# A change to a kernel

A Trainium2 kernel in raw Bass. Each change is traced through the code before it is run; then its result is given, and at the end why.

## The inputs

The reference program's inputs, by name, type and shape:

~~~text
x: float32 [32, 128, 1024]
ctx_4096: float32 [32, 128, 1024]
L0_xattn_Wq: float32 [128, 128]
L0_xattn_bq: float32 [128]
L0_xattn_Wk: float32 [128, 128]
L0_xattn_bk: float32 [128]
L0_xattn_Wv: float32 [128, 128]
L0_xattn_bv: float32 [128]
L0_xattn_Wo: float32 [128, 128]
L0_xattn_bo: float32 [128]
L0_xattn_gn_w: float32 [128]
L0_xattn_gn_b: float32 [128]
L1_xattn_Wq: float32 [1024, 1024]
L1_xattn_Aq: float32 [1024, 16]
L1_xattn_Bq: float32 [16, 1024]
L1_xattn_Wk: float32 [1024, 256]
L1_xattn_Ak: float32 [1024, 16]
L1_xattn_Bk: float32 [16, 256]
L1_xattn_Wv: float32 [1024, 256]
L1_xattn_Av: float32 [1024, 16]
L1_xattn_Bv: float32 [16, 256]
L1_xattn_Wo: float32 [1024, 1024]
L1_xattn_Ao: float32 [1024, 16]
L1_xattn_Bo: float32 [16, 1024]
~~~

## The kernel

This version passes the check below. Parts that the changes do not touch are left out, as marked.

~~~python
from contextlib import ExitStack
import concourse.bass as bass
from concourse import mybir
F32 = mybir.dt.float32
F32R = mybir.dt.float32r
BF16 = mybir.dt.bfloat16
ALU = mybir.AluOpType
ACT = mybir.ActivationFunctionType
AX_X = mybir.AxisListType.X
P = 128
BANK = 512
DMA = 16
def xattn_two_layers(nc, x, ctx_4096, Wq0, bq0, Wk0, bk0, Wv0, bv0, Wo0, bo0, gn_w, gn_b,
                     Wq, Aq, Bq, Wk, Ak, Bk, Wv, Av, Bv, Wo, Ao, Bo, out):
    B, E, L = x.shape
    HID = Wq.shape[1]
    KV = Wk.shape[1]
    R = Aq.shape[1]
    NC = HID // P
# ... lines 20 to 24 left out
    GQ = P // HD
    NQ = NKV // GQ
# ... lines 27 to 29 left out
    GB = 4
# ... lines 31 to 38 left out
    assert E == P and HALF == BANK and 2 * KV == BANK and GQ * P == BANK and L == HID
    with ExitStack() as ctx:
# ... lines 41 to 58 left out
        wo_dram = scratch("wo_dram", (4, P, GROUP, BANK))
        ident = sb("ident", [P, P])
# ... lines 61 to 77 left out
        w_raw = [sb(f"w_raw{i}", [P, BANK]) for i in range(2)]
        lora_cols = {"kv": 2 * KV, "q": HID, "o": HID}
        lora_aT = {m: sb(f"lora_aT_{m}", [P, HID], F32R) for m in ("kv", "o")}
        lora_b = {m: sb(f"lora_b_{m}", [P, lora_cols[m]], F32R) for m in ("kv", "o")}
        lora_a, lora_a3, lora_b3 = {}, {}, {}
        def lora_raw(m):
            lora_a[m] = sb(f"lora_a_{m}", [P, NC, 2 * R])
            lora_a3[m] = sb(f"lora_a3_{m}", [P, NC, P])
            lora_b3[m] = sb(f"lora_b3_{m}", [P, lora_cols[m]])
        ones_avg = sb("ones_avg", [P, P])
        w0T = sb("w0T", [P, 3, P])
        wv0 = sb("wv0", [P, P])
        bias_rows = sb("bias_rows", [1, 2, P])
        ones_row = sb("ones_row", [1, P])
        bqk = sb("bqk", [P, 2, P])
# ... lines 93 to 99 left out
        gram = sb("gram", [P, P])
# ... lines 101 to 113 left out
        lora_aT["q"] = sb("lora_aT_q", [P, HID], F32R)
        lora_b["q"] = sb("lora_b_q", [P, HID], F32R)
# ... lines 116 to 118 left out
        w0_raw = sb("w0_raw", [P, 3, P])
        for m in ("kv", "q"):
            lora_raw(m)
        assert at[0] <= shared
        SCORE_ROWS, STACK_ROWS, LSE_ROWS = slice(0, 3 * HD), slice(0, 3 * HD + 2), slice(3 * HD, 3 * HD + 2)
        BOTH_ROWS, THIRD_ROWS = slice(0, 2 * HD), slice(2 * HD, 3 * HD)
        PIECE = 2 * GROUP * BANK * 4
# ... lines 126 to 133 left out
        probT = sb("probT", [P, PROBS, BANK])
        c_sb = sb("c_sb", [P, 4, BANK])
# ... lines 136 to 150 left out
        def tile_at(name, place, dtype=F32):
            at[0] = place
            return sb(name, [P, GROUP, BANK], dtype)
# ... lines 154 to 165 left out
        s2_sb = sb("s2_sb", [P, BANK])
        h_blk = [sb(f"h_blk{i}", [P, BANK]) for i in range(2)]
# ... lines 168 to 170 left out
        h_blk += [sb(f"h_blk{i}", [P, BANK]) for i in (2, 3)]
        banks = [ctx.enter_context(nc.psum_tensor(f"bank{i}", [P, 2 * BANK], F32)) for i in range(4)]
        def bank(i):
            return banks[i // 2][:, i % 2 * BANK:(i % 2 + 1) * BANK]
        def f32(ap):
            return ap.bitcast(F32)
        wqT0, wkT0, woT0 = (w0T[:, i, :] for i in range(3))
        S = {n: ctx.enter_context(nc.semaphore(n)) for n in (
            "const", "y_in0", "y_in1", "x_in0", "x_in1", "w_raw0", "w_raw1", "w0_in", "cols_in", "lora_in_kv", "lora_in_q", "lora_in_o",
            "wkv_in0", "wkv_in1", "lora_stack_kv", "lora_stack_q", "lora_stack_o", "lora_b_hi", "lora_b_lo", "lora_turn", "lora_hi", "lora_aT",
            "w0_turn", "bias_spread", "w0T", "bqk", "bq_scaled", "score_bias",
            "prep_mm", "prep_merged", "prep_hi", "wkv_lo_pool", "wkv_lo_dve", "prep_lo",
            "wo_out0", "wo_out1",
            "yT_mm", "yT_hi", "yT_lo", "ysum", "gram_mm", "gram_m", "gram_h", "gram_turn", "gram", "t1_mm", "t1", "sbq",
# ... lines 185 to 187 left out
            "kv", "kv_keys", "kT_mm", "kT_hi", "kT", "h_out0", "h_out1", "kv_out0", "kv_out1", "stack_ones",
# ... lines 189 to 195 left out
        CONST = {n: i + 1 for i, n in enumerate((
            "zero_kv", "ident_zero", "mask_zero", "ident", "above", "mask", "ones", "avg", "zero_q", "zero_o"))}
        units = [("kv", c, 0) for c in range(NC)]
        units += [("q", c, half) for c in range(NC) for half in range(2)]
        units += [("o", *of) for c in range(GROUP) for of in ((c, 0), (c, 1), (c + GROUP, 1), (c + GROUP, 0))]
        N_UNITS = len(units)
        FIRST_Q, FIRST_O = NC, NC + 2 * NC
# ... lines 203 to 214 stand in the diff
            if n < FIRST_O:
                return DMA * ((n - FIRST_Q) // 2 + 1)
            return DMA * NC + DMA * GQ * ((n - FIRST_O) // 2 + 1)
        def raw_piece(n):
            return wkv_raw[:, units[n][1], :] if n < FIRST_Q else w_raw[raw_of(n)][:]
        def prep_parts(n):
            m, c, half = units[n]
            raw = raw_piece(n)
            if m == "kv":
# ... lines 224 to 228 left out
            return DMA * ((n - FIRST_O) // 2 + 1)
        factors = {"kv": ((Ak, 0, Bk, 0), (Av, R, Bv, KV)), "q": ((Aq, 0, Bq, 0),), "o": ((Ao, 0, Bo, 0),)}
        LORA_IN = {"kv": 8 * DMA, "q": 4 * DMA, "o": 11 * DMA}
        LORA_AT = {"kv": 0, "q": 2, "o": 4}
        small_uses = [(("lora", m, h), "lora_aT", LORA_AT[m] + h + 1) for m in ("kv",) for h in range(2)]
        small_uses += [(("prep", n), "prep_merged", n + 1) for n in range(NC)]
        for b in range(1, B):
# ... lines 236 to 244 stand in the diff
        for i, key in enumerate(("t1", "gram", "n1", "s", None, "mix")):
            if key:
                small[key, 0] = bank(4 + i % 2)
# ... lines 248 to 253 stand in the diff
        END = QUERY_SLOTS + STEP * PAIRS
        PRODUCT_SLOTS = {i: (m, part) for m, both in enumerate(((0, 1), (2, 3), (4, 5), (7, 8), (9, 10), (11, 12), (13, 15)))
                         for part, i in enumerate(both)}
        AHEAD = 19
        FIRST_SCORES, LAST_TURN, LAST_EARLY = 24, QUERY_SLOTS - 4 * NC, QUERY_SLOTS - AHEAD - 5
        def step_of(w):
            return divmod(w - QUERY_SLOTS, STEP)
# ... lines 261 to 310 left out
        def score_half(n):
            group, of = divmod(n // GQ, GB * NQ)
            q, b = divmod(of, GB)
            return NQ * (GB * group + b) + q
        def score_bank(n):
            return bank(5 + n % 3 if score_slot[n] < LAST_EARLY else 6 + n % 2)
# ... lines 317 to 323 left out
        def again_bank(n):
            return bank(4 + n % 2)
        def out_bank(pair, m):
            if pair == PAIRS - 1 and m > 2:
                return bank(m + 1)
            return bank(2 if m in (0, 4) else (m in (2, 5)) ^ (pair % 2))
# ... lines 330 to 380 left out
        def log_columns(chunk):
            first = LOG_GROUPS[chunk][0] % GB * GB * NQ
            return slice(first, first + GB * NQ * len(LOG_GROUPS[chunk]))
# ... lines 384 to 387 left out
        def turned(i):
            return bank(turn_bank(i)).rearrange("p (c n) -> p c n", c=GROUP)
# ... lines 390 to 393 left out
        def tensor_program(pe):
            def small_bank(*key):
                if key in small_freed:
                    name, count = small_freed[key]
                    pe.wait_ge(S[name], count)
                return small[key]
            def turn_y(b):
                if b >= B:
                    return
                pe.wait_ge(S[f"y_in{b % 2}"], DMA * (b // 2 + 1))
                if b:
                    pe.wait_ge(S["yT_lo"], 2 * b)
                else:
                    pe.wait_ge(S["const"], CONST["ident"])
                for c in range(NC):
# ... lines 409 to 428 stand in the diff
            def turn_layer0():
                pe.wait_ge(S["w0_in"], 6 * DMA)
                pe.wait_ge(S["const"], CONST["ones"])
# ... lines 432 to 437 stand in the diff
            def gram_products(b):
                if b:
                    pe.wait_ge(S["gram_m"], b)
# ... lines 441 to 446 stand in the diff
                    m = pe.matmul(bank(3)[:, 0:2 * P], yT[b % 2][:, c, 0, :], yT[b % 2][:, c, :, :],
                                  start=c == 0, stop=c == NC - 1)
                m.then_inc(S["gram_mm"], 1)
            def kv_products(b, chunks):
                for c in chunks:
                    if c == 0 and b:
                        pe.wait_ge(S["kv"], b)
                    if b == 0:
                        pe.wait_ge(S["yT_lo"], c // 4 + 1)
                        pe.wait_ge(S["wkv_lo_dve" if c % 2 else "wkv_lo_pool"], c // 2 + 1)
                    for part, w in ((0, wkv_hi), (0, wkv_lo), (1, wkv_hi)):
                        first = c == 0 and part == 0 and w is wkv_hi
                        m = pe.matmul(bank(2), yT[b % 2][:, c, part, :], w[:, c, :], start=first,
                                      stop=c == NC - 1 and part == 1)
                    if c == NC - 1:
# ... lines 462 to 469 stand in the diff
                ps = small_bank("st1", b)
                pe.wait_ge(S["const"], CONST["avg"])
                pe.wait_ge(S["st"], b + 1)
                pe.matmul(ps[:, 0:1], ones_avg[:], st, start=True, stop=True).then_inc(S["st1_mm"], 1)
            def var_product(b):
                ps = small_bank("st2", b)
                pe.wait_ge(S["st2"], b + 1)
                pe.matmul(ps[:, 0:1], ones_avg[:], st2, start=True, stop=True).then_inc(S["st2_mm"], 1)
            def t1_product(b):
                ps = small_bank("t1", b)
                pe.wait_ge(S["w0T"], 1)
                pe.wait_ge(S["gram"], b + 1)
                pe.matmul(ps[:, 0:P], gram[:], wkT0, start=True, stop=True).then_inc(S["t1_mm"], 1)
            def score_product(b):
                ps = small_bank("s", b)
                pe.wait_ge(S["t1"], b + 1)
                pe.matmul(ps[:, 0:P], wqT0, t1[:], start=True, stop=False)
                pe.wait_ge(S["sbq"], b + 1)
                pe.matmul(ps[:, 0:P], s_bq[:], wkT0, start=False, stop=True).then_inc(S["s_mm"], 1)
            def n1_product(b):
                ps = small_bank("n1", b)
                pe.wait_ge(S["att"], b + 1)
                pe.matmul(ps[:, 0:P], att[:], woT0, start=True, stop=True).then_inc(S["n1_mm"], 1)
            def mix_product(b):
                ps = small_bank("mix", b)
# ... lines 495 to 497 left out
                pe.matmul(ps[:, 0:P], wv0[:], n1[:], start=True, stop=True)
                pe.matmul(ps[:, P:P + 1], n1[:], bv_col, start=True, stop=True).then_inc(S["mix_mm"], 1)
            def turn_k(b):
                ps = small_bank("kT", b)
                pe.wait_ge(S["kv_keys"], b + 1)
                for c in range(KV // P):
                    m = pe.transpose(ps[:, c * P:(c + 1) * P], kv_sb[b % 2][:, c * P:(c + 1) * P], ident[:])
                m.then_inc(S["kT_mm"], 1)
            def mixed_x(b):
                pe.wait_ge(S["bqk"], 1)
# ... lines 508 to 511 left out
                for part, xs in ((0, x_hi), (0, x_lo), (1, x_hi)):
                    for half in range(2):
                        m = pe.matmul(bank(4 + half), mix_split[:, part, :], xs[:, half * BANK:(half + 1) * BANK],
                                      start=part == 0 and xs is x_hi, stop=part == 1)
                m.then_inc(S["mx_mm"], 1)
            def turn_h(i):
# ... lines 518 to 522 left out
                elif turn_bank(i) == 3:
                    pe.wait_ge(S["gram_m"], B)
                    pe.wait_ge(S["gram_h"], B)
                else:
                    pe.wait_ge(S["kv"], B)
                pe.wait_ge(S[f"h_in{b % 2}"], DMA * (b // 2 + 1))
                for c in range(GROUP):
                    m = pe.transpose(bank(turn_bank(i))[:, c * P:(c + 1) * P],
                                     h_in[b % 2][:, (GROUP * half + c) * P:(GROUP * half + c + 1) * P], ident[:])
                m.then_inc(S["hT_mm"], 1)
            def project_first(w):
# ... lines 534 to 540 left out
                for c in range(quarter % 2 * GROUP, quarter % 2 * GROUP + GROUP):
                    for part, of in ((0, 0), (1, 0), (0, 1)):
                        m = pe.matmul(bank(u)[:, 2 * both * P:2 * (both + 1) * P], wq[:, u, part, c, :], hT[1][:, both, of, c, :],
                                      start=c == 0 and part == 0 and of == 0, stop=c == NC - 1 and of == 1)
                if both and quarter % 2:
                    m.then_inc(S["q_mm"], 1)
            def project_q(w):
# ... lines 548 to 552 left out
                for c in (2 * quarter, 2 * quarter + 1):
                    for part, of in ((0, 0), (1, 0), (0, 1)):
                        m = pe.matmul(bank(u % 2).rearrange("p (a n) -> p a n", a=2), wq[:, block, part, c, :],
                                      hT[(group + 1) % 2][:, :, of, c, :],
                                      start=c == 0 and part == 0 and of == 0, stop=c == NC - 1 and of == 1)
                if quarter == 3:
                    m.then_inc(S["q_mm"], 1)
            def project_o(pair, m, part):
# ... lines 561 to 591 left out
                for c in (2 * part, 2 * part + 1):
                    for of, w in ((0, 0), (0, 1), (1, 0)):
                        mm = pe.matmul(out_bank(pair, m), op[m][:, of, c, :], wo[m][w][:, c, :],
                                       start=c == 0 and of == 0 and w == 0, stop=c == GROUP - 1 and of == 1)
# ... lines 596 to 614 left out
            def turn_log(chunk):
# ... lines 616 to 624 left out
                for i in range(len(LOG_GROUPS[chunk])):
                    first = columns.start + i * GB * NQ
                    m = pe.transpose(bank(3)[:, i * P:(i + 1) * P],
                                     maxes[:, first:first + GB * NQ, :, :].rearrange("p h g j -> p (h g j)"), ident[:])
# ... lines 629 to 644 left out
            def context(k, w):
                pe.wait_ge(S[f"v_in{k % 2}"], DMA * (k // 2 + 1))
                if k:
                    pe.wait_ge(S["c"], k)
                pe.wait_ge(S["lse_lo"], sum(slot + LOG_ROWS <= w for slot in log_slot.values()))
                pe.wait_ge(S["st_exp"], GQ * (k + 1))
                for g in range(GQ):
                    m = pe.matmul(bank(3)[g * HD:(g + 1) * HD, :], v_in[:, k % 2, g, :],
# ... lines 653 to 666 stand in the diff
            score_product(0)
            kv_products(0, (1,))
            prep_product(5)
            turn_y(1)
            kv_products(0, (2,))
            prep_product(6)
            n1_product(0)
            kv_products(0, (3,))
            prep_product(7)
# ... lines 676 to 678 left out
            mixed_x(0)
            kv_products(0, (7,))
            for b in range(1, B):
                gram_products(b)
                last = b == B - 1
                kv_products(b, (0,))
                turn_gram(b)
# ... lines 686 to 703 stand in the diff
                kv_products(b, (6,))
                mix_product(b)
                if last:
# ... lines 707 to 714 stand in the diff
                    turn_h(3)
                mixed_x(b)
            turn_k(B - 1)
            for w in range(END):
                if w in score_at:
                    scores(score_at[w])
                if w < 4:
# ... lines 722 to 734 left out
                if w == 2:
                    var_product(B - 1)
                if w in context_at:
                    context(context_at[w], w)
                for n in again_at.get(w, ()):
                    scores_again(n)
                chunk = log_chunk(w, LOG_TURN)
# ... lines 742 to 751 stand in the diff
            def round_yT(b, half):
                if b >= B:
                    return
                if b >= 2 and half == 0:
                    act.wait_ge(S["kv_mm"], b - 1)
                    act.wait_ge(S["gram_mm"], b - 1)
                act.wait_ge(S["yT_mm"], 2 * b + half + 1)
                act.copy(yT_half(b, half, 0), bank(half).rearrange("p (c n) -> p c n", c=4)).then_inc(S["yT_hi"], 1)
# ... lines 760 to 766 stand in the diff
                act.wait_ge(S["prep_merged"], n + 1)
                act.copy(hi, raw).then_inc(S["prep_hi"], 1)
            def out_hi(m, half):
                of = slice(2 * half, 2 * half + 2)
                if half == 0:
                    if m in (0, 1, 5):
                        act.wait_ge(S[f"wo_in{(0, 3, 0, 0, 0, 2)[m]}"], DMA)
# ... lines 774 to 776 left out
                act.copy(wo[m][0][:, of, :], wo_raw[m][:, of, :]).then_inc(S["wo_hi"], 1)
            def begin_gram(b):
                if b:
                    act.wait_ge(S["gram_turn"], b)
                    act.wait_ge(S["gram_h"], b)
                act.wait_ge(S["gram_mm"], b + 1)
                act.copy(gram_mixed[:], bank(3)[:, P:2 * P]).then_inc(S["gram_m"], 1)
            def turn_layer0():
                act.wait_ge(S["w0_turn"], 1)
                act.copy(w0T[:].rearrange("p a b -> p (a b)"), bank(4)[:, 0:3 * P]).then_inc(S["w0T"], 1)
                act.wait_ge(S["bias_spread"], 1)
                act.copy(bqk[:].rearrange("p a b -> p (a b)"), bank(5)[:, 0:2 * P]).then_inc(S["bqk"], 1)
            def split_x(b):
# ... lines 790 to 792 left out
                act.copy(x_hi[:], x_in[b % 2][:]).then_inc(S["x_hi"], 1)
            def sum_y(b):
# ... lines 795 to 799 left out
                act.activation(lora_aT["kv"][:] if b else x_hi[:], y_in[b % 2][:], ACT.Copy,
                               accum_out=y_sum[:, b % 2:b % 2 + 1]).then_inc(S["ysum"], 1)
            def scale_bias(b):
                if b:
                    act.wait_ge(S["s_mm"], b)
                act.wait_ge(S["ysum"], b + 1)
                act.activation(s_bq[:], bqk[:, 0, :], ACT.Copy, scale=y_sum[:, b % 2:b % 2 + 1]).then_inc(S["sbq"], 1)
            def round_mix(b):
                act.wait_ge(S["mix"], b + 1)
                act.copy(mix_split[:, 0, :], mix[:]).then_inc(S["mix_hi"], 1)
# ... lines 810 to 813 left out
            def evacuate_n1(b):
# ... lines 815 to 817 left out
                act.copy(n1[:], small["n1", b][:, 0:P]).then_inc(S["n1"], 1)
# ... lines 819 to 823 left out
            def evacuate_kv(b):
# ... lines 825 to 827 left out
                act.copy(kv_sb[b % 2][:, 0:KV].rearrange("p (q d g) -> p q d g", q=NQ, d=HD),
                         bank(2)[:, 0:KV].rearrange("p (q g d) -> p q d g", q=NQ, g=GQ)).then_inc(S["kv_keys"], 1)
                act.copy(kv_sb[b % 2][:, KV:2 * KV], bank(2)[:, KV:2 * KV]).then_inc(S["kv"], 1)
            def evacuate_kT(b):
# ... lines 832 to 834 left out
                act.copy(kT_sb[b % 2][:, :, 0, :], small["kT", b][:, 0:KV].rearrange("p (q t) -> p q t", q=NQ)).then_inc(S["kT_hi"], 1)
            def round_hT(i):
# ... lines 837 to 840 left out
                act.copy(hT_tile(i)[0], turned(i)).then_inc(S["hT_hi"], 1)
# ... lines 842 to 865 left out
            def evacuate_context(k):
# ... lines 867 to 870 left out
                    act.wait_ge(S["op_lo"], PRODUCTS * (k // 4 - 1) + (5, 6, 4, 7)[k % 4])
                    if k % 4 == 2:
                        act.wait_ge(S["o"], READS * (k // 4 - 1) + 3)
                act.wait_ge(S["pv_mm"], k + 1)
                act.copy(c_sb[:, k % 4, :], bank(3)).then_inc(S["c"], 1)
            def keep_product(pair):
                act.wait_ge(S["op_lo"], PRODUCTS * pair + 4)
# ... lines 878 to 907 stand in the diff
            evacuate_kv(0)
            for b in range(1, B):
                last = b == B - 1
                if b == 1:
                    begin_gram(b)
                    split_x(b)
                else:
# ... lines 915 to 920 stand in the diff
                softmax0(b)
                if last:
# ... lines 923 to 928 stand in the diff
                round_mix(b)
                if last:
# ... lines 931 to 941 stand in the diff
                    round_hT(3)
            evacuate_kT(B - 1)
            for w in range(END + 1):
                for n in again_at.get(w - 1, ()):
                    probabilities(n)
                if w - 1 in context_at:
# ... lines 948 to 953 left out
                if w == 4:
                    write_h(B - 1)
                for part in WO_UPPER.get(w, ()):
                    out_hi(*part)
                if w in log_at:
                    logarithms(log_at[w])
# ... lines 960 to 974 stand in the diff
                    return
                dve.wait_ge(S["yT_hi"], 2 * b + half + 1)
                dve.tensor_tensor(yT_half(b, half, 1), bank(half).rearrange("p (c n) -> p c n", c=4),
                                  f32(yT_half(b, half, 0)), ALU.subtract).then_inc(S["yT_lo"], 1)
            def prep_merge(n):
                raw = raw_piece(n)
                if n < FIRST_Q:
                    if n % (NC // 2) == 0:
                        dve.wait_ge(S[f"wkv_in{n // (NC // 2)}"], 2 * DMA)
                else:
                    dve.wait_ge(S[f"w_raw{raw_of(n)}"], raw_in(n))
                dve.wait_ge(S["prep_mm"], n + 1)
                dve.scalar_tensor_tensor(raw, small["prep", n], LORA_SCALE, raw, ALU.mult, ALU.add).then_inc(S["prep_merged"], 1)
            def begin_gram(b):
                if b:
                    dve.wait_ge(S["t1_mm"], b)
                dve.wait_ge(S["gram_m"], b + 1)
                dve.tensor_tensor(gram[:], bank(3)[:, 0:P], gram_mixed[:], ALU.add).then_inc(S["gram_h"], 1)
            def finish_gram(b):
                dve.wait_ge(S["gram_h"], b + 1)
                dve.wait_ge(S["gram_turn"], b + 1)
                dve.tensor_tensor(gram[:], small["gram", b][:, 0:P], gram[:], ALU.add).then_inc(S["gram"], 1)
            def evacuate_t1(b):
                dve.wait_ge(S["ysum"], b + 1)
                dve.wait_ge(S["t1_mm"], b + 1)
                dve.scalar_tensor_tensor(t1[:], bqk[:, 1, :], y_sum[:, b % 2:b % 2 + 1], small["t1", b][:, 0:P],
                                         ALU.mult, ALU.add).then_inc(S["t1"], 1)
            def partition_stats(b):
                dve.wait_ge(S["xbias"], b + 1)
                dve.wait_ge(S["mx_mm"], b + 1)
                for half in range(2):
                    dve.bn_stats(bn[:, half, :], bank(4 + half)).then_inc(S["bn"], 1)
# ... lines 1007 to 1010 left out
            def deviation(b):
                mean = small["st1", b][:, 0:1]
                dve.wait_ge(S["st1_mm"], b + 1)
                dve.tensor_tensor(dev, st, mean, ALU.subtract).then_inc(S["dev"], 1)
                dve.tensor_tensor(nm, xbias, mean, ALU.subtract).then_inc(S["nm"], 1)
                dve.wait_ge(S["dev"], b + 1)
                dve.tensor_scalar(st2, dev, dev, mv[:, 1:2], ALU.mult, ALU.add).then_inc(S["st2"], 1)
            def norm_factors(b):
# ... lines 1019 to 1021 left out
                dve.tensor_scalar(ve, small["st2", b][:, 0:1], EPS, None, ALU.add).then_inc(S["ve"], 1)
# ... lines 1023 to 1028 left out
            def softmax0_begin(b):
# ... lines 1030 to 1034 left out
                dve.scalar_tensor_tensor(att[:], small["s", b][:, 0:P], SCORE0, score_bias[:],
# ... lines 1036 to 1045 left out
            def add_mix(b):
                ps = small["mix", b]
                dve.wait_ge(S["mix_mm"], b + 1)
                dve.tensor_tensor(mix[:], ps[:, 0:P], ident[:], ALU.add).then_inc(S["mix"], 1)
                dve.tensor_tensor(xbias, ps[:, P:P + 1], bo_col, ALU.add).then_inc(S["xbias"], 1)
            def rest_mix(b):
                dve.wait_ge(S["mix_hi"], b + 1)
                dve.tensor_tensor(mix_split[:, 1, :], mix[:], f32(mix_split[:, 0, :]), ALU.subtract).then_inc(S["mix_lo"], 1)
            def split_hT(i):
# ... lines 1055 to 1064 left out
                dve.tensor_tensor(lo, turned(i), f32(hi), ALU.subtract).then_inc(S["hT_lo"], 1)
            def rest_kT(b):
                dve.wait_ge(S["kT_hi"], b + 1)
                dve.tensor_tensor(kT_sb[b % 2][:, :, 1, :], small["kT", b][:, 0:KV].rearrange("p (q t) -> p q t", q=NQ),
                                  f32(kT_sb[b % 2][:, :, 0, :]), ALU.subtract).then_inc(S["kT"], 1)
            def split_q(u):
                pair, of = divmod(u, 2)
                hi, lo = (q_part[pair % 2][:, part, :, of, :] for part in range(2))
                made = bank(u % 2).rearrange("p (b n) -> p b n", b=GB)
# ... lines 1074 to 1078 left out
                if pair >= 2 and of == 0:
# ... lines 1080 to 1083 left out
                dve.tensor_tensor(lo, made, f32(hi), ALU.subtract).then_inc(S["q_lo"], 1)
# ... lines 1085 to 1103 left out
            def log_split(chunk):
# ... lines 1105 to 1107 left out
                rows = bank(3)[:, 0:groups * P].rearrange("p (a n) -> p a n", a=groups)
# ... lines 1109 to 1115 left out
                dve.tensor_tensor(lo.bitcast(F32R), rows, hi, ALU.subtract).then_inc(S["lse_lo"], 1)
            def out_lo(m, half):
                of = slice(2 * half, 2 * half + 2)
# ... lines 1119 to 1121 left out
                dve.tensor_tensor(wo[m][1][:, of, :], wo_raw[m][:, of, :], f32(wo[m][0][:, of, :]),
                                  ALU.subtract).then_inc(S["wo_lo"], 1)
            def split_op(pair, m):
# ... lines 1125 to 1140 left out
                dve.tensor_tensor(op_part(m, 1), tile, f32(op_part(m, 0)), ALU.subtract).then_inc(S["op_lo"], 1)
            def combine(pair, which):
                a11, a12, a21, a22 = (c_sb[:, i, :] for i in range(4))
                if which == 1:
                    dve.wait_ge(S["c"], 4 * pair + 4)
                    dve.wait_ge(S["op_lo"], PRODUCTS * pair + 1)
                    dve.tensor_tensor(a11, a11, a21, ALU.subtract).then_inc(S["comb"], 1)
                elif which == 2:
# ... lines 1149 to 1153 left out
                    dve.tensor_tensor(s2_sb[:], a22, a11, ALU.subtract).then_inc(S["comb"], 1)
# ... lines 1155 to 1157 left out
                else:
                    dve.wait_ge(S["op_lo"], PRODUCTS * pair + 2)
                    dve.wait_ge(S["comb"], 4 * pair + 3)
                    dve.tensor_tensor(a12, a12, s2_sb[:], ALU.subtract).then_inc(S["comb"], 1)
# ... lines 1162 to 1205 left out
            dve.wait_ge(S["lora_in_kv"], LORA_IN["kv"])
            for q in range(3):
                dve.tensor_scalar(lora_a3["kv"][:, :, 32 * q:32 * q + 2 * R], lora_a["kv"][:, :, 0:2 * R], 1.0, None,
                                  ALU.mult).then_inc(S["lora_stack_kv"], 1)
            dve.tensor_scalar(lora_b["kv"][:], lora_b3["kv"][:], 1.0, None, ALU.mult).then_inc(S["lora_stack_kv"], 1)
            dve.wait_ge(S["lora_stack_kv"], 4)
            dve.tensor_tensor(lora_b["kv"][64:96, :], lora_b3["kv"][64:96, :], f32(lora_b["kv"][64:96, :]),
                              ALU.subtract).then_inc(S["lora_stack_kv"], 1)
            def prep_lower(n):
                raw, hi, lo = prep_parts(n)
# ... lines 1216 to 1222 stand in the diff
            begin_gram(0)
            prep_merge(2)
            finish_gram(0)
# ... lines 1226 to 1251 stand in the diff
                finish_gram(b)
# ... lines 1253 to 1267 stand in the diff
                if last:
                    split_hT(1)
                add_mix(b)
                rest_mix(b)
# ... lines 1272 to 1279 stand in the diff
                    split_hT(3)
            rest_kT(B - 1)
            partition_stats(B - 1)
            for w in range(END + 1):
                if w in score_at:
                    maxima(score_at[w])
                if w - 1 in turn_at:
# ... lines 1287 to 1332 left out
        def gpsimd_program(pool):
            pool.memset(lora_b3["kv"][:], 0.0)
            pool.memset(lora_a3["kv"][:], 0.0).then_inc(S["const"], 1)
            pool.memset(ident[:], 0.0).then_inc(S["const"], 1)
            pool.memset(score_bias[:], 0.0).then_inc(S["const"], 1)
            pool.wait_ge(S["const"], CONST["ident_zero"])
            pool.affine_select(out=ident[:], in_=ident[:], compare_op=ALU.not_equal, fill=1.0, base=0,
# ... lines 1340 to 1350 left out
            for m in ("q", "o"):
                pool.memset(lora_b3[m][:], 0.0)
                pool.memset(lora_a3[m][:], 0.0).then_inc(S["const"], 1)
            def prep_rest(n):
                raw, hi, lo = prep_parts(n)
                pool.wait_ge(S["prep_hi"], n + 1)
                pool.tensor_tensor(lo, raw, f32(hi), ALU.subtract).then_inc(S["wkv_lo_pool" if n < FIRST_Q else "prep_lo"], 1)
            def out_sum(made, a, b):
                for c in range(GROUP):
                    done = pool.tensor_tensor(made[:, c, :], a[:, c, :], b[:, c, :], ALU.subtract)
# ... lines 1361 to 1380 left out
            def stack_lora(m):
                stack = S[f"lora_stack_{m}"]
                pool.wait_ge(S["const"], CONST[f"zero_{m}"])
                pool.wait_ge(S[f"lora_in_{m}"], LORA_IN[m])
                for q in range(3):
                    pool.tensor_scalar(lora_a3[m][:, :, 32 * q:32 * q + R], lora_a[m][:, :, 0:R], 1.0, None,
                                       ALU.mult).then_inc(stack, 1)
            def lower_x(b):
                pool.wait_ge(S["x_hi"], b + 1)
                pool.tensor_tensor(x_lo[:], x_in[b % 2][:], f32(x_hi[:]), ALU.subtract).then_inc(S["x_lo"], 1)
# ... lines 1391 to 1395 left out
            stack_lora("q")
            for b in range(1, B):
                lower_x(b)
                if units_of(b - 1) and units_of(b - 1)[-1] < FIRST_O:
                    prep_rest(units_of(b - 1)[-1])
                power(b - 1)
                if b == 1:
                    stack_lora("o")
                for n in units_of(b)[:-1]:
# ... lines 1405 to 1411 left out
        def sync_program(sp):
# ... lines 1413 to 1423 left out
            def load_lora_b(m):
                sp.wait_ge(S["const"], CONST[f"zero_{m}"])
                for a, first, b, col in factors[m]:
                    for q in range(3):
                        sp.dma_start(lora_b3[m][32 * q + first:32 * q + first + R, col:col + b.shape[1]],
                                     b).then_inc(S[f"lora_in_{m}"], DMA)
            def load_y(b):
                if b >= B:
                    return
                if b >= 2:
                    sp.wait_ge(S["yT_mm"], 2 * (b - 1))
                    sp.wait_ge(S["ysum"], b - 1)
                sp.dma_start(y_in[b % 2][:], ctx_4096[b]).then_inc(S[f"y_in{b % 2}"], DMA)
# ... lines 1437 to 1443 left out
            def load_raw(n):
# ... lines 1445 to 1447 left out
                of = slice(half * BANK, (half + 1) * BANK)
                i = raw_of(n)
                if FIRST_Q + 2 <= n < FIRST_O + 2:
                    sp.wait_ge(S["prep_lo"], n - 2 - FIRST_Q + 1)
                elif n >= FIRST_O + 2:
                    sp.wait_ge(S[f"wo_out{i}"], raw_out(n - 2))
                if m == "q":
                    sp.dma_start(w_raw[i][:], Wq[c * P:(c + 1) * P, of]).then_inc(S[f"w_raw{i}"], DMA)
                else:
                    rows = Wo.rearrange("(q g j d) n -> q j g d n", q=NQ, g=GQ, j=GROUP)[c // GROUP, c % GROUP]
                    for g in range(GQ):
                        sp.dma_start(w_raw[i][g * HD:(g + 1) * HD, :], rows[g, :, of]).then_inc(S[f"w_raw{i}"], DMA)
# ... lines 1460 to 1471 left out
            def write_kv(b):
                sp.wait_ge(S["kv"], b + 1)
# ... lines 1474 to 1482 left out
            def put_q(pair):
                group, of = divmod(pair, NC // 2)
                q, j = divmod(2 * of, GROUP)
# ... lines 1486 to 1533 left out
            def load_rows(k):
                group, of = divmod(k, GB * NQ)
# ... lines 1536 to 1540 left out
                sp.dma_start(f32(again_stack(k)[LSE_ROWS, :, :, :]).rearrange("a g j n -> a (g j) n"),
                             lse_dram[group, of * HEADS:(of + 1) * HEADS].rearrange("r a n -> a r n")).then_inc(
# ... lines 1543 to 1560 left out
            def block_of(pair, i):
                return 2 * pair + i // 2, slice((0, 1, 1, 0)[i] * BANK, ((0, 1, 1, 0)[i] + 1) * BANK)
            def load_block(pair, i):
                if pair >= PAIRS:
                    return
                b, of = block_of(pair, i)
# ... lines 1567 to 1570 left out
                sp.dma_start(h_blk[i][:], h_dram[b][:, of]).then_inc(S[f"h_blk{i}"], DMA)
            def write_block(pair, i):
                b, of = block_of(pair, i)
                sp.wait_ge(S["o"], READS * pair + BLOCK_DONE[i])
                sp.dma_start(out[b][:, of], h_blk[i][:]).then_inc(S[f"out{i}"], DMA)
            load_lora_a("kv")
            load_lora_b("kv")
            for i in range(2):
                chunks = slice(i * NC // 2, (i + 1) * NC // 2)
                sp.dma_start(wkv_raw[:, chunks, 0:KV],
# ... lines 1581 to 1590 stand in the diff
            load_raw(FIRST_Q + 1)
            load_lora_a("o")
            load_lora_b("o")
            for b in range(B):
                load_y(b + 2)
                load_x(b + 1)
                if b == B - 3:
# ... lines 1598 to 1600 left out
                if b and units_of(b - 1):
                    finish_unit(units_of(b - 1)[-1])
# ... lines 1603 to 1609 left out
                for n in units_of(b)[:-1]:
# ... lines 1611 to 1702 left out
~~~

## The check

Each version is built for the chip and then run in the instruction-level simulator with its race detector on. The run must end, and the outputs must be finite and agree with the reference within bounds. A version can fail by a data race, a semaphore race, a deadlock, NaN or inf, wrong values, a read of memory that it has not written, or a refusal by the build. The simulator fills memory that was never written with NaN and refuses most reads of bytes that still belong to an earlier tile.

## Change 1, to the kernel above

~~~diff
--- before.py
+++ after.py
@@ -203,12 +203,12 @@
         def units_of(b):
             if b < 2:
                 return ()
-            if b < 4:
+            if b < 5:
                 return (FIRST_Q + b - 2,)
-            if b < 6:
-                return (FIRST_Q + 2 * b - 6, FIRST_Q + 2 * b - 5)
+            if b < 7:
+                return (FIRST_Q + 2 * b - 7, FIRST_Q + 2 * b - 6)
             return (FIRST_Q + b,)
-        STACKED = {1: "q", 2: "o"}
+        STACKED = {1: "q", 3: "o"}
         def raw_of(n):
             return (n - FIRST_Q) % 2
         def raw_in(n):
@@ -236,9 +236,6 @@
             small_uses += [(("gram", b), "gram", b + 1), (("st1", b - 1), "nm", b), (("t1", b), "t1", b + 1),
                            (("st2", b - 1), "ve", b), (("s", b), "s_sb", b + 1), (("n1", b), "n1", b + 1),
                            (("mix", b), "xbias", b + 1), (("kT", b - 1), "kT", b)]
-            if b in STACKED:
-                m = STACKED[b]
-                small_uses += [(("lora", m, h), "lora_aT", LORA_AT[m] + h + 1) for h in range(2)]
             small_uses += [(("prep", n), "prep_merged", n + 1) for n in units_of(b)[-1:]]
         small_uses += [(("kT", B - 1), "kT", B), (("st1", B - 1), "nm", B), (("st2", B - 1), "ve", B)]
         small = {key: bank(6 + i % 2) for i, (key, _, _) in enumerate(small_uses)}
@@ -248,6 +245,9 @@
         for b in range(B):
             for n in units_of(b)[:-1]:
                 small["prep", n] = bank(3)
+        for m in ("q", "o"):
+            for half in range(2):
+                small["lora", m, half] = bank(3)
         small_freed = {key: small_uses[i - 2][1:] for i, (key, _, _) in enumerate(small_uses) if i >= 2}
         QUERY_SLOTS = 4 * NC * NG
         STEP = 16
@@ -409,20 +409,21 @@
                     m = pe.transpose(banks[0][:, c * P:(c + 1) * P], y_in[b % 2][:, c * P:(c + 1) * P], ident[:])
                     if c % 4 == 3:
                         m.then_inc(S["yT_mm"], 1)
-            def stack_lora(m):
+            def stack_lora(m, half):
                 pe.wait_ge(S[f"lora_stack_{m}"], 3)
-                for half in range(2):
-                    ps = small_bank("lora", m, half)
-                    for c in range(4):
-                        t = pe.transpose(ps[:, c * P:(c + 1) * P], lora_a3[m][:, 4 * half + c, :], ident[:])
-                    t.then_inc(S["lora_turn"], 1)
+                if m != "kv" and half == 1:
+                    pe.wait_ge(S["lora_aT"], LORA_AT[m] + 1)
+                ps = small_bank("lora", m, half)
+                for c in range(4):
+                    t = pe.transpose(ps[:, c * P:(c + 1) * P], lora_a3[m][:, 4 * half + c, :], ident[:])
+                t.then_inc(S["lora_turn"], 1)
             def prep_product(n):
                 m, c, half = units[n]
                 ps = small_bank("prep", n)
                 if m == "kv":
                     pe.wait_ge(S["lora_stack_kv"], 5)
                 else:
-                    pe.wait_ge(S["lora_b_lo"], 1 + (m == "o"))
+                    pe.wait_ge(S["lora_b_lo"], 4 if m == "o" else 2)
                 pe.wait_ge(S["lora_aT"], LORA_AT[m] + 2)
                 pe.matmul(ps, lora_aT[m][:, c * P:(c + 1) * P], lora_b[m][:, half * BANK:(half + 1) * BANK],
                           start=True, stop=True).then_inc(S["prep_mm"], 1)
@@ -432,6 +433,8 @@
                 for i in range(3):
                     m = pe.transpose(bank(4)[:, i * P:(i + 1) * P], w0_raw[:, i, :], ident[:])
                 m.then_inc(S["w0_turn"], 1)
+            def spread_biases():
+                pe.wait_ge(S["gram"], 1)
                 for i in range(2):
                     m = pe.matmul(bank(5)[:, i * P:(i + 1) * P], ones_row[:], bias_rows[:, i, :], start=True, stop=True)
                 m.then_inc(S["bias_spread"], 1)
@@ -441,6 +444,8 @@
                     pe.wait_ge(S["gram_h"], b)
                 if units_of(b - 1)[:-1]:
                     pe.wait_ge(S["prep_merged"], units_of(b - 1)[0] + 1)
+                if b - 1 in STACKED:
+                    pe.wait_ge(S["lora_aT"], LORA_AT[STACKED[b - 1]] + 2)
                 for c in range(NC):
                     if c % 4 == 0:
                         pe.wait_ge(S["yT_lo"], 2 * b + c // 4 + 1)
@@ -462,8 +467,6 @@
                         m.then_inc(S["kv_mm"], 1)
             def turn_gram(b):
                 ps = small_bank("gram", b)
-                if b == 0:
-                    pe.wait_ge(S["bqk"], 1)
                 pe.wait_ge(S["gram_m"], b + 1)
                 pe.transpose(ps[:, 0:P], gram_mixed[:], ident[:]).then_inc(S["gram_turn"], 1)
             def mean_product(b):
@@ -653,14 +656,16 @@
                                   probT[:, (GQ * k + g) % PROBS, :], start=True, stop=True)
                 m.then_inc(S["pv_mm"], 1)
             turn_y(0)
-            stack_lora("kv")
-            turn_layer0()
+            for half in range(2):
+                stack_lora("kv", half)
             prep_product(0)
             prep_product(1)
             gram_products(0)
             prep_product(2)
             turn_gram(0)
+            turn_layer0()
             prep_product(3)
+            spread_biases()
             t1_product(0)
             kv_products(0, (0,))
             prep_product(4)
@@ -686,18 +691,20 @@
                 kv_products(b, (1,))
                 mean_product(b - 1)
                 t1_product(b)
+                if b in STACKED:
+                    stack_lora(STACKED[b], 0)
                 kv_products(b, (2,))
                 var_product(b - 1)
                 score_product(b)
                 turn_y(b + 1)
+                for n in units_of(b)[:-1]:
+                    prep_product(n)
                 kv_products(b, (3, 4))
                 if last:
                     turn_h(0)
                 kv_products(b, (5,))
-                for n in units_of(b)[:-1]:
-                    pe.wait_ge(S["gram_m"], b + 1)
-                    pe.wait_ge(S["gram_h"], b + 1)
-                    prep_product(n)
+                if b in STACKED:
+                    stack_lora(STACKED[b], 1)
                 n1_product(b)
                 if last:
                     turn_h(1)
@@ -707,8 +714,6 @@
                     turn_h(2)
                 kv_products(b, (7,))
                 turn_k(b - 1)
-                if b in STACKED:
-                    stack_lora(STACKED[b])
                 for n in units_of(b)[-1:]:
                     prep_product(n)
                 if last:
@@ -742,10 +747,9 @@
                 if chunk is not None:
                     turn_log(chunk)
         def scalar_program(act):
-            def stack_lora(m):
-                for half in range(2):
-                    act.wait_ge(S["lora_turn"], LORA_AT[m] + half + 1)
-                    act.copy(lora_aT[m][:, half * BANK:(half + 1) * BANK], small["lora", m, half]).then_inc(S["lora_hi"], 1)
+            def stack_lora(m, half):
+                act.wait_ge(S["lora_turn"], LORA_AT[m] + half + 1)
+                act.copy(lora_aT[m][:, half * BANK:(half + 1) * BANK], small["lora", m, half]).then_inc(S["lora_hi"], 1)
             def round_factor(m):
                 act.wait_ge(S[f"lora_in_{m}"], LORA_IN[m])
                 act.copy(lora_b[m][:], lora_b3[m][:]).then_inc(S["lora_b_hi"], 1)
@@ -760,7 +764,7 @@
             def prep_round(n):
                 raw, hi, lo = prep_parts(n)
                 if n == FIRST_Q:
-                    act.wait_ge(S["lora_b_lo"], 1)
+                    act.wait_ge(S["lora_b_lo"], 2)
                     act.wait_ge(S["lora_aT"], LORA_AT["q"] + 2)
                     act.wait_ge(S["wkv_lo_pool"], NC // 2)
                     act.wait_ge(S["wkv_lo_dve"], NC // 2)
@@ -878,30 +882,27 @@
                 act.wait_ge(S["o_mm"], PRODUCTS * pair + 1)
                 act.copy(c_sb[:, 2, :], out_bank(pair, 0)).then_inc(S["kept"], 1)
             act.dma_start(y_in[0][:], ctx_4096[0]).then_inc(S["y_in0"], DMA)
-            for dst, src in ((w0_raw[:, 0, :], Wq0), (w0_raw[:, 1, :], Wk0), (w0_raw[:, 2, :], Wo0), (wv0[:], Wv0)):
-                act.dma_start(dst, src).then_inc(S["w0_in"], DMA)
-            for row, src in ((0, bq0), (1, bk0)):
-                act.dma_start(bias_rows[:, row, :], src.rearrange("(a n) -> a n", a=1)).then_inc(S["w0_in"], DMA)
             sum_y(0)
             for half in range(2):
                 round_yT(0, half)
-            stack_lora("kv")
-            turn_layer0()
-            act.wait_ge(S["bqk"], 1)
-            scale_bias(0)
+            for half in range(2):
+                stack_lora("kv", half)
             prep_round(0)
             prep_round(1)
             begin_gram(0)
             prep_round(2)
+            turn_layer0()
+            act.wait_ge(S["bqk"], 1)
+            scale_bias(0)
+            prep_round(3)
             split_x(0)
-            prep_round(3)
             prep_round(4)
             softmax0(0)
             prep_round(5)
             round_yT(1, 0)
-            round_yT(1, 1)
             evacuate_n1(0)
             prep_round(6)
+            round_yT(1, 1)
             prep_round(7)
             round_mix(0)
             sum_y(1)
@@ -915,6 +916,10 @@
                     split_x(b)
                     begin_gram(b)
                 scale_bias(b)
+                if b in STACKED:
+                    stack_lora(STACKED[b], 0)
+                if b - 1 in STACKED:
+                    round_factor(STACKED[b - 1])
                 if units_of(b - 1) and units_of(b - 1)[-1] < FIRST_O:
                     prep_round(units_of(b - 1)[-1])
                 round_yT(b + 1, 0)
@@ -923,6 +928,8 @@
                     round_hT(0)
                 write_h(b - 1)
                 round_yT(b + 1, 1)
+                if b in STACKED:
+                    stack_lora(STACKED[b], 1)
                 evacuate_n1(b)
                 if last:
                     round_hT(1)
@@ -931,11 +938,7 @@
                     round_hT(2)
                 evacuate_kv(b)
                 evacuate_kT(b - 1)
-                if b in STACKED:
-                    stack_lora(STACKED[b])
                 sum_y(b + 1)
-                if b in STACKED:
-                    round_factor(STACKED[b])
                 for n in units_of(b)[:-1]:
                     prep_round(n)
                 if last:
@@ -960,15 +963,15 @@
                 if w in score_at:
                     exponents(score_at[w])
         def vector_program(dve):
-            def stack_lora(m):
-                for half in range(2):
-                    ps = small["lora", m, half]
-                    dst = lora_aT[m][:, half * BANK:(half + 1) * BANK]
-                    dve.wait_ge(S["lora_hi"], LORA_AT[m] + half + 1)
-                    dve.tensor_tensor(dst[32:64, :], ps[32:64, :], f32(dst[32:64, :]), ALU.subtract).then_inc(S["lora_aT"], 1)
-            def rest_factor(m):
+            def stack_lora(m, half):
+                ps = small["lora", m, half]
+                dst = lora_aT[m][:, half * BANK:(half + 1) * BANK]
+                dve.wait_ge(S["lora_hi"], LORA_AT[m] + half + 1)
+                dve.tensor_tensor(dst[32:64, :], ps[32:64, :], f32(dst[32:64, :]), ALU.subtract).then_inc(S["lora_aT"], 1)
+            def rest_factor(m, half):
+                of = slice(half * BANK, (half + 1) * BANK)
                 dve.wait_ge(S["lora_b_hi"], 1 + (m == "o"))
-                dve.tensor_tensor(lora_b[m][64:96, :], lora_b3[m][64:96, :], f32(lora_b[m][64:96, :]),
+                dve.tensor_tensor(lora_b[m][64:96, of], lora_b3[m][64:96, of], f32(lora_b[m][64:96, of]),
                                   ALU.subtract).then_inc(S["lora_b_lo"], 1)
             def rest_yT(b, half):
                 if b >= B:
@@ -1216,7 +1219,8 @@
                 dve.wait_ge(S["prep_hi"], n + 1)
                 dve.tensor_tensor(lo, raw, f32(hi), ALU.subtract).then_inc(S["wkv_lo_dve"], 1)
             rest_yT(0, 0)
-            stack_lora("kv")
+            for half in range(2):
+                stack_lora("kv", half)
             rest_yT(0, 1)
             prep_merge(0)
             prep_merge(1)
@@ -1226,26 +1230,26 @@
             prep_lower(1)
             prep_merge(3)
             dve.wait_ge(S["bqk"], 1)
+            evacuate_t1(0)
+            prep_merge(4)
             dve.wait_ge(S["const"], CONST["mask"])
             dve.wait_ge(S["cols_in"], 5 * DMA)
             dve.tensor_scalar(bq_scaled[:], bq_col, SCORE0 * L, None, ALU.mult).then_inc(S["bq_scaled"], 1)
             dve.wait_ge(S["bq_scaled"], 1)
             dve.scalar_tensor_tensor(score_bias[:], bqk[:, 1, :], bq_scaled[:], score_bias[:],
                                      ALU.mult, ALU.add).then_inc(S["score_bias"], 1)
-            evacuate_t1(0)
-            prep_merge(4)
             softmax0_begin(0)
+            prep_lower(3)
             prep_merge(5)
             softmax0_end(0)
-            prep_lower(3)
             prep_merge(6)
             rest_yT(1, 0)
+            prep_lower(5)
             prep_merge(7)
+            rest_yT(1, 1)
             add_mix(0)
-            prep_lower(5)
+            prep_lower(7)
             rest_mix(0)
-            rest_yT(1, 1)
-            prep_lower(7)
             for b in range(1, B):
                 partition_stats(b - 1)
                 begin_gram(b)
@@ -1253,15 +1257,21 @@
                 deviation(b - 1)
                 evacuate_t1(b)
                 norm_factors(b - 1)
+                if b in STACKED:
+                    stack_lora(STACKED[b], 0)
                 softmax0_begin(b)
                 norm_scale(b - 1)
                 rest_yT(b + 1, 0)
                 softmax0_end(b)
-                rest_yT(b + 1, 1)
-                if b - 1 in STACKED:
-                    rest_factor(STACKED[b - 1])
                 for n in units_of(b)[:-1]:
                     prep_merge(n)
+                if b - 1 in STACKED:
+                    rest_factor(STACKED[b - 1], 0)
+                rest_yT(b + 1, 1)
+                if b in STACKED:
+                    stack_lora(STACKED[b], 1)
+                if b - 1 in STACKED:
+                    rest_factor(STACKED[b - 1], 1)
                 last = b == B - 1
                 if last:
                     split_hT(0)
@@ -1272,8 +1282,6 @@
                 if last:
                     split_hT(2)
                 rest_kT(b - 1)
-                if b in STACKED:
-                    stack_lora(STACKED[b])
                 for n in units_of(b)[-1:]:
                     prep_merge(n)
                 if last:
@@ -1581,10 +1589,14 @@
                              Wk.rearrange("(c p) n -> p c n", p=P)[:, chunks, :]).then_inc(S[f"wkv_in{i}"], DMA)
                 sp.dma_start(wkv_raw[:, chunks, KV:2 * KV],
                              Wv.rearrange("(c p) n -> p c n", p=P)[:, chunks, :]).then_inc(S[f"wkv_in{i}"], DMA)
+            for dst, src in ((w0_raw[:, 0, :], Wq0), (w0_raw[:, 1, :], Wk0), (w0_raw[:, 2, :], Wo0), (wv0[:], Wv0)):
+                sp.dma_start(dst, src).then_inc(S["w0_in"], DMA)
+            for row, src in ((0, bq0), (1, bk0)):
+                sp.dma_start(bias_rows[:, row, :], src.rearrange("(a n) -> a n", a=1)).then_inc(S["w0_in"], DMA)
             load_x(0)
-            load_y(1)
             for col, src in ((bq_col, bq0), (bv_col, bv0), (bo_col, bo0), (gnw_col, gn_w), (gnb_col, gn_b)):
                 sp.dma_start(col, src.rearrange("(n a) -> n a", a=1)).then_inc(S["cols_in"], DMA)
+            load_y(1)
             load_lora_a("q")
             load_lora_b("q")
             load_raw(FIRST_Q)
~~~

### Trace

1. Hunks in order.
- `units_of`: q units regrouped; `STACKED` becomes {1: "q", 3: "o"}.
- `small_uses`: q/o lora entries removed and mapped to `bank(3)`.
- PE: `stack_lora` by half, `lora_b_lo` 2/4, bias products split into `spread_biases`, a new wait in `gram_products`, the `bqk` wait dropped from `turn_gram`.
- PE order: layer-0 turn later, stacking spread over an iteration, bank-3 preps earlier without their gram waits.
- ACT: stacking by half, `round_factor` one iteration later, prologue reordered, w0 DMAs gone.
- DVE: stacking and `rest_factor` by half, prologue reordered.
- SP: w0 DMAs added, `load_y(1)` after the columns.

2. Are the units still contiguous? With F = `FIRST_Q`: b=2,3,4 give F, F+1, F+2; b=5 gives F+3, F+4; b=6 gives F+5, F+6; b=7 gives F+7. Each unit occurs once, and `prep_mm`, `prep_merged` and `prep_hi` keep their order. Each b≥2 still contributes one rotating prep. Removing four lora entries leaves the later parity of banks 6 and 7 unchanged.

3. Does the rotation still match PE order? For b it is gram, st1, t1, st2, s, n1, mix, kT, prep. PE issues turn_gram, mean, t1, var, score, n1, mix, turn_k, last prep. `small_freed` is two uses back: s waits for t1's evacuation, n1 for `ve`, mix for `s_sb`. The removed loras leave no hole.

4. Bank 3, first trip b=1. Is half 0 ordered after the gram readers? `t1_product(1)` waits `gram` ≥ 2. `finish_gram(1)` increments it only after `gram_h` ≥ 2, and PE's `turn_gram(1)` waited `gram_m` ≥ 2. ACT and DVE have both finished with bank 3. Half 0 then brings `lora_turn` to 3; ACT copies and brings `lora_hi` to 3; DVE subtracts and brings `lora_aT` to 3. Half 1 waits `LORA_AT[m] + 1` = 3, so both readers are done. `gram_products(2)` waits `LORA_AT["q"] + 2` = 4. For o at b=3 the numbers are 5 and 6, and `gram_products(4)` waits 6. These waits close both directions, as the PSUM collision rule of the Trainium skill requires.

5. Bank 3 for preps: b=5 uses F+3. The explicit `gram_m` and `gram_h` waits are removed, but `prep_product(n)` follows `t1_product(b)` on PE, so `gram` ≥ b+1 implies both. `gram_products(b)` retains the `prep_merged` wait on `units_of(b - 1)[0] + 1`. Iterations 5 and 6 are not stacking iterations, so lora and prep do not share bank 3 there.

6. Bank 5 in the prologue: `turn_gram(0)` now writes it without a `bqk` wait. This is its first use, because the bias products moved after it. `spread_biases` waits `gram` ≥ 1, which follows DVE's read. ACT's copy increments `bqk`; DVE waits `bqk` before `evacuate_t1(0)`, and `score_product(0)` waits `t1` before overwriting bank 5. Bank 4 is read before `w0T` reaches 1, for which `t1_product` waits.

7. Who fills the layer-0 inputs? SP issues four matrices and two bias rows, six increments of 16, and PE waits `6 * DMA` before either product group. The full count means landed data by the Trainium skill's DMA page. `wv0` is covered by that wait. `ones_row` is covered by `CONST["ones"]` in the PE's `turn_layer0`.

8. Can the prologue deadlock? ACT reaches `turn_layer0` after `prep_round(2)`. It needs `bias_spread`, which needs PE's prep 3 and `gram`. DVE gives merges 0 to 2 and `finish_gram(0)` first, so prep 3, waiting for `prep_merged` ≥ 2, runs. DVE's `prep_lower(1)` needs `prep_hi` ≥ 2, already supplied. DVE then waits `bqk`, which depends on no later DVE operation. `evacuate_t1(0)` needs t1, issued after the bias products. ACT's `prep_round(4)` needs merge 4, placed before `softmax0_begin(0)`; the exponent can run. Chunk 1 needs `prep_lower(1)`, chunk 3 needs `prep_lower(3)`, both earlier.

9. Further on: merge 6 needs prep 6 after `turn_y(1)`, whose `yT_lo` ≥ 2 is met. `rest_yT(1, 0)` needs `round_yT(1, 0)`, before `evacuate_n1(0)`. `rest_yT(1, 1)` needs ACT after `prep_round(6)`, hence merge 7's predecessor only. Merge 7 needs prep 7 after n1, and att is ready. `prep_lower(7)` needs `prep_hi` = 8, from merge 7. It precedes `rest_mix(0)`, and PE's chunk 7 comes after `mixed_x(0)`; neither waits backwards. The queues advance.

10. Can b=1 deadlock? DVE waits for `st2_mm` in `norm_factors(0)`, then `lora_hi` 3. PE gives the q transpose, chunk 2 and var without needing `lora_aT`. ACT copies after `scale_bias(1)`, so score can go on. Half 1 needs DVE's half 0, placed before `softmax0_begin(1)`. ACT's half 1 follows `round_yT(2, 1)`, and DVE's follows `rest_yT(2, 1)`. Both match PE's order. The same holds at b=3, where `lora_stack_o` comes from Pool at b=1.

11. Factor counts: q gives `lora_b_lo` 1, 2 at b=2; o gives 3, 4 at b=4. PE waits 2 or 4, and `prep_round(FIRST_Q)` at b=3 waits 2. The two halves 0:512 and 512:1024 cover HID = 1024. All increments are DVE's, so no foreign increment satisfies a wait. The first o unit is at b=16, far later. One read moved later is `lora_b3["o"]` at b=4, beside ACT's F+1 rounding. Its placement is left out; only kv and q raws are printed in that list, so no overlap is shown. Any unseen overwriter's wait cannot be checked.

12. Raw pieces: prep F+3 at b=5 needs its load after `prep_lo` for F+1, rounded at b=4. F+5 at b=6 needs F+3, rounded at the end of b=5. No dependence reaches forward; parts of SP's order are left out.

13. No failing line was found. The riskiest access is the lora transpose into bank 3 among the gram products, closed by `t1_product`'s `gram` wait and the added `lora_aT` waits. The remaining doubt is the hidden placement of the o factors and hidden SP waits. The forecast is a pass.

Verdict before the run: it passes the check (chance of passing: 77 in 100).

### Result

The version passed the check. It also gave the right result on a Trainium2 chip.

## Why change 1 passed

A near version failed with a data race:

~~~text
RaceCondition: Single-core race (core 0)
READ(bqk_78) without proper synchronization with prior op WRITE(bqk_78) which is Activation instruction #12, but this READ is only synchronized with Activation instructions through #9.
Prior Instruction I-9558 : ACT TensorCopy wait:S[bias_spread]>=1 out=[dt.float32@bqk_78_set:[[256, 128], [1, 256]]] in=[dt.float32@bank2_set+512:[[1024, 128], [1, 256]]]  update:S[bqk]++1
Current Instruction I-9560 : ACT Activation wait:S[ysum]>=1 out=[dt.float32@s_bq_87_set:[[128, 128], [1, 128]]] in=[dt.float32@bqk_78_set:[[256, 128], [1, 128]], 0, dt.float32@y_sum_83_set:[[2, 128], [1, 1]], 0] func=ActivationFunctionType.Copy  update:S[sbq]++1
~~~

From that version to this one:

~~~diff
--- before.py
+++ after.py
@@ -893,4 +893,5 @@
             prep_round(2)
             turn_layer0()
+            act.wait_ge(S["bqk"], 1)
             scale_bias(0)
             prep_round(3)
@@ -1229,4 +1230,5 @@
             prep_lower(1)
             prep_merge(3)
+            dve.wait_ge(S["bqk"], 1)
             evacuate_t1(0)
             prep_merge(4)
~~~

`turn_layer0` on the ACT queue writes `bqk` with `act.copy(...).then_inc(S["bqk"], 1)`, and `scale_bias(0)` reads `bqk[:, 0, :]` next. The change moves both behind `prep_round(2)`. Inside `scale_bias(0)` the one active wait is `ysum`, raised by the earlier `sum_y(0)`, so it says nothing about the copy. `act.wait_ge(S["bqk"], 1)` between the two calls supplies the order.

Without it, the near version's Activation waits for `S[ysum]>=1` and is synchronized with Activation instructions through #9, while the write of `bqk` is #12. The message thus gives the deciding rule: queue order on the ScalarE does not make the write visible. The Trainium skill's VectorE page supports it, with a stale read measured for a ScalarE accumulator output used as the next `scale`. It does not measure this full-tile case.

The other restored line, `dve.wait_ge(S["bqk"], 1)`, guards `evacuate_t1(0)`, which reads `bqk[:, 1, :]`. Its own waits, `ysum` and `t1_mm`, do not cover the copy: `t1_product` waits for `w0T` and `gram`, and `turn_gram(0)` has lost its `bqk` wait. Removing that line alone is likely a second race, not run.

The bank 3 reuse by the lora transposes holds by `gram` ≥ 2 and then `lora_aT` at 3 and 4 for q, and by `gram` ≥ 4 and then `lora_aT` at 5 and 6 for o.

The trace in hindsight. The forecast was right. Steps 4 and 5 close the bank 3 reuse and step 8 the prologue cycle. Step 6 finds the DVE guard, "DVE waits `bqk` before `evacuate_t1(0)`", but no step notices the ACT wait between the copy and `scale_bias(0)`, the place where the near version failed, so the trace closed that risk in part. Step 10 relied on the left-out body of `norm_factors`, step 11 on the unprinted placement of the o factors, step 12 on hidden SP lines. The pass settles those doubts for the checked run.

To carry over. When a prologue is reordered, check each ScalarE write and the next ScalarE read of the same tile for a wait that covers the write, on the writer's own semaphore or through another engine, or for an explicit drain, and check that readers on other engines did not depend on a wait the change removed.
